# A change to a kernel

A Trainium2 kernel in raw Bass. Each change is traced through the code before it is run; then its result is given, and at the end why.

## The inputs

From the reference program:

~~~python
kernel_name = 'mk_gnn_preln_d4_gnn_r32_91e867'
~~~

The reference program's inputs, by name, type and shape:

~~~text
x: float32 [3125, 96]
src: int32 [100000]
dst: int32 [100000]
edge_attr_32: float32 [100000, 32]
edge_attr_96: float32 [100000, 96]
L1_gnn_W1: float32 [96, 96]
L1_gnn_b1: float32 [96]
L1_gnn_W2: float32 [96, 96]
L1_gnn_b2: float32 [96]
L1_gnn_W3: float32 [96, 96]
L1_gnn_b3: float32 [96]
L2_gnn_W1: float32 [96, 96]
L2_gnn_b1: float32 [96]
L2_gnn_W2: float32 [96, 96]
L2_gnn_b2: float32 [96]
L3_gnn_mW1: float32 [128, 96]
L3_gnn_mb1: float32 [96]
L3_gnn_mW2: float32 [96, 96]
L3_gnn_mb2: float32 [96]
L3_gnn_gW1: float32 [128, 96]
L3_gnn_gb1: float32 [96]
L3_gnn_gW2: float32 [96, 1]
L3_gnn_gb2: float32 [1]
L3_gnn_uW1: float32 [192, 96]
L3_gnn_ub1: float32 [96]
L3_gnn_uW2: float32 [96, 96]
L3_gnn_ub2: float32 [96]
L3_gnn_ln_g: float32 [96]
L3_gnn_ln_b: float32 [96]
~~~

## The kernel

This version passes the check below. Parts that the changes do not touch are left out, as marked.

~~~python
import concourse.bass as bass
from concourse import mybir
from contextlib import ExitStack
N = 3125
D = 96
DE = 32
E = 100000
NP = 125
NT = N // NP
EP = 128
GT = 8
NG = 98
ET = NG * GT
SUB = 4
NPAIR = ET // 2
CW = N + 3
BANK = 512
HOPS = 10
ALPHA = 0.1
BETA = 0.9
THETA = BETA ** HOPS + ALPHA * sum(BETA ** i for i in range(HOPS))
LIFT = 64.0
EPS = 1e-5
LOADS = 25
FAR = 8192.0
SPAN = 64
RING = 7
LAG = 2
KEPT = 6
SLOTS = 3
STEPS = 8191
WIN = 20
NW = -(-N // WIN)
WB = 4
WG = 12
ROUND = 12582912.0
WROW = 28
PAIRS = 65535
GROUPS = [(m, min(4, NT - m)) for m in range(0, NT, 4)]
CHUNKS = [(0, 8), (8, 16), (16, 22), (22, 25)]
F32 = mybir.dt.float32
F16 = mybir.dt.float16
BF16 = mybir.dt.bfloat16
I32 = mybir.dt.int32
ALU = mybir.AluOpType
ACT = mybir.ActivationFunctionType
AX = mybir.AxisListType.X
def spread(ap, n):
    return ap.unsqueeze(2).to_broadcast([ap.shape[0], ap.shape[1], n])
def within(nc, value, most):
    return nc.s_assert_within(value, 0, most, skip_runtime_bounds_check_because=
                              "the tables that the bounds are read from hold it in this range for any edges")
class Chain:
    def __init__(self, engine, sem):
        self.engine, self.sem, self.count = engine, sem, 0
    def __call__(self, instruction):
        self.count += 1
        instruction.then_inc(self.sem, 1)
        self.engine.wait_ge(self.sem, self.count)
def inverse_root(nc, link, act_in, act_out, dve, value, root, inv, tmp, nth):
    dve.sem_inc(act_in, 1)
    dve.wait_ge(act_out, nth)
    link(nc.vector.reciprocal(inv, root))
    link(nc.vector.tensor_tensor(tmp, inv, inv, ALU.mult))
    link(nc.vector.tensor_tensor(tmp, tmp, value, ALU.mult))
    link(nc.vector.tensor_scalar(tmp, tmp, -0.5, 1.5, ALU.mult, ALU.add))
    link(nc.vector.tensor_tensor(inv, inv, tmp, ALU.mult))
def normalize_relu(nc, link, act_in, act_out, dve, x, h, square, s, nth, relu=True):
    mean, var, root, inv, tmp = (s[:, i, :] for i in range(5))
    link(nc.vector.reduce_sum(mean, x, AX))
    link(nc.vector.tensor_scalar(mean, mean, 1.0 / D, None, ALU.mult))
    link(nc.vector.tensor_tensor(h, x, spread(mean, D), ALU.subtract))
    link(nc.vector.tensor_tensor(square, h, h, ALU.mult))
    link(nc.vector.reduce_sum(var, square, AX))
    link(nc.vector.tensor_scalar(var, var, 1.0 / D, EPS, ALU.mult, ALU.add))
    inverse_root(nc, link, act_in, act_out, dve, var, root, inv, tmp, nth)
    if relu:
        link(nc.vector.scalar_tensor_tensor(out=h, in0=h, scalar=0.0, in1=spread(inv, D),
                                            op0=ALU.max, op1=ALU.mult))
    else:
        link(nc.vector.tensor_tensor(h, h, spread(inv, D), ALU.mult))
class Memory:
    def __init__(self, nc, ctx, stage):
        self.nc, self.ctx, self.stage = nc, ctx, stage
    def sb(self, name, shape, dt):
        return self.ctx.enter_context(self.nc.sbuf_tensor(f"{self.stage}_{name}", shape, dt))
    def ps(self, name, shape, dt):
        return self.ctx.enter_context(self.nc.psum_tensor(f"{self.stage}_{name}", shape, dt))
    def sem(self, name):
        return self.ctx.enter_context(self.nc.semaphore(f"{self.stage}_{name}"))
def count_edges(nc, g, x, src, dst, dst_groups):
    with ExitStack() as ctx:
        m = Memory(nc, ctx, "cnt")
        work = g["work"]
        hot = [m.sb(f"hot{i}", [EP, 2 * BANK], F16) for i in range(2)]
        near = m.sb("near", [EP, 2 * BANK], F16)
        iota = work[:, 5 * BANK:5 * BANK + WIN * NT]
        pairs2 = work[:, 6 * BANK:6 * BANK + 256].rearrange("p (c i) -> p c i", i=2)
# ... lines 99 to 105 stand in the diff
        dst_i = low[:, 6000:6000 + ET].bitcast(I32)
        src_i = low[:, 6800:6800 + ET].bitcast(I32)
        src_f = low[:, 7600:7600 + ET]
        high = low[:, 8400:8400 + ET]
        starts = low[:, 9200:9200 + NW + 1]
        starts_far = low[:, 9400:9400 + NW + 1]
        groups_i = low[:NG, 0:1024].bitcast(I32)
        groups_f = low[:NG, 1024:2048]
        tmin = low[:NG, 2048:2048 + GT]
        tmax = low[:NG, 2064:2064 + GT]
        tile_no = low[:NG, 2110:2110 + GT]
        before = low[:, 2600:2728]
        lowest = low[:NG, 2560:2561]
        highest = low[:NG, 2561:2562]
        strides = low[:NG, 2562:2563]
        first = low[:NG, 2800:2800 + NW]
        last = low[:NG, 3000:3000 + NW]
        lo_part = low[:NG, 3200:3200 + NW]
        hi_part = low[:NG, 3400:3400 + NW]
        span = low[:, 3600:3606].rearrange("p (a c) -> p a c", a=2)
        in_lo = low[:NG, 10000:10000 + GT * NW].rearrange("p (j c) -> p j c", c=GT)
        in_hi = low[:NG, 12000:12000 + GT * NW].rearrange("p (j c) -> p j c", c=GT)
        tables_ps = m.ps("tables_ps", [128, 3, BANK], F32)
        sums = m.ps("sums", [128, WB, BANK], F32)
        table_ps = tables_ps[:, 0, :]
        wins_ps = tables_ps[:, 1, :]
        steps_ps = tables_ps[:, 2, :]
        loaded = m.sem("loaded"); made = m.sem("made"); chain = m.sem("chain")
        root_asked = m.sem("root_asked"); root_done = m.sem("root_done")
# ... lines 135 to 141 stand in the diff
        block = ctx.enter_context(nc.Block())
        def slot_parts(of, at):
            slot = within(nc, of.snap(at), BANK)
            return slot, [hot[i][:, bass.ds(slot, WIN * NT)] for i in range(2)], near[:, bass.ds(slot, 256)]
        def windows(of, i, n=WG, lows=False):
            row = wins[0:1, bass.ds(i * WROW, n + 1 + n if lows else n + 1)]
            _, got = nc.values_load_multi_w_load_instructions(
                row, engines=[of], min_val=0, max_val=NW * NPAIR,
                skip_runtime_bounds_check_because="the table is made on the chip from the numbers of pairs")
            return [v & PAIRS for v in got[0:n + 1]], got[n + 1:]
        @block.sync
        def _(sp):
            sp.dma_start(groups_i, dst_groups).then_inc(loaded, 16)
            sp.dma_start(src_i, src).then_inc(loaded, 16)
            sp.dma_start(dst_i, dst).then_inc(loaded, 16)
            sp.dma_start(g["x"][:, :, :], x.rearrange("(t p) d -> p t d", p=NP)).then_inc(loaded, 16)
        @block.gpsimd
        def _(pool):
            nc.gpsimd.iota(first, [[WIN, NW]], base=0, channel_multiplier=0,
                           allow_small_or_imprecise_dtypes=True).then_inc(made, 1)
            nc.gpsimd.iota(last, [[WIN, NW]], base=WIN - 1, channel_multiplier=0,
                           allow_small_or_imprecise_dtypes=True).then_inc(made, 1)
            nc.gpsimd.iota(tile_no, [[1, GT]], base=0, channel_multiplier=GT,
                           allow_small_or_imprecise_dtypes=True).then_inc(made, 1)
            nc.gpsimd.memset(ident[:, :], 0.0).then_inc(placed, 1)
            nc.gpsimd.memset(before, 1.0).then_inc(placed, 1)
            nc.gpsimd.memset(starts, 1.0).then_inc(placed, 1)
            nc.gpsimd.memset(starts_far, 1.0).then_inc(placed, 1)
            nc.gpsimd.memset(zeros, 0.0).then_inc(made, 1)
            pool.wait_ge(placed, 4)
            nc.gpsimd.affine_select(out=ident[:, :], in_=ident[:, :], compare_op=ALU.not_equal, fill=1.0,
                                    base=0, pattern=[[-1, 128]], channel_multiplier=1).then_inc(made, 1)
            nc.gpsimd.affine_select(out=before, in_=before, compare_op=ALU.is_gt, fill=0.0,
                                    base=0, pattern=[[1, 128]], channel_multiplier=-1).then_inc(made, 1)
            nc.gpsimd.affine_select(out=starts, in_=starts, compare_op=ALU.is_gt, fill=0.0,
# ... lines 177 to 183 stand in the diff
            nc.gpsimd.iota(pairs2, [[1, 128], [0, 2]], base=0, channel_multiplier=0,
# ... lines 185 to 200 stand in the diff
                empty(w, j % WB, min(WIN, N - w * WIN), bounds[j + 1])
            act.wait_ge(root_asked, 1)
            nc.scalar.activation(g["s"][:, 2, :], g["s"][:, 1, :], ACT.Sqrt).then_inc(root_done, 1)
        @block.vector
        def _(dve):
            link = Chain(dve, chain)
            dve.wait_ge(loaded, 64)
            dve.wait_ge(made, 11)
            link(nc.vector.tensor_copy(groups_f, groups_i))
            by_tile = groups_f.rearrange("p (c e) -> p c e", c=GT)
            link(nc.vector.tensor_reduce(tmin, by_tile, AX, ALU.min))
            link(nc.vector.tensor_reduce(tmax, by_tile, AX, ALU.max))
            wide = [NG, NW, GT]
            mins = tmin.unsqueeze(1).to_broadcast(wide)
            maxs = tmax.unsqueeze(1).to_broadcast(wide)
            link(nc.vector.tensor_tensor(in_lo, mins, spread(last, GT), ALU.is_le))
            link(nc.vector.tensor_tensor(in_hi, maxs, spread(first, GT), ALU.is_ge))
            link(nc.vector.tensor_tensor(in_lo, in_lo, in_hi, ALU.mult))
            link(nc.vector.tensor_copy(in_hi, in_lo))
            link(nc.vector.tensor_scalar(tile_no, tile_no, 1.0, None, ALU.add))
            numbers = tile_no.unsqueeze(1).to_broadcast(wide)
            link(nc.vector.tensor_tensor(in_hi, in_hi, numbers, ALU.mult))
            link(nc.vector.tensor_scalar(tile_no, tile_no, -(FAR + 1.0), None, ALU.add))
            link(nc.vector.tensor_tensor(in_lo, in_lo, numbers, ALU.mult))
            link(nc.vector.tensor_reduce(lo_part, in_lo, AX, ALU.min))
            nc.vector.tensor_reduce(hi_part, in_hi, AX, ALU.max).then_inc(parts, 1)
            link(nc.vector.tensor_reduce(lowest, tmin, AX, ALU.min))
            link(nc.vector.tensor_reduce(highest, tmax, AX, ALU.max))
            link(nc.vector.tensor_tensor(strides, highest, lowest, ALU.subtract))
            link(nc.vector.tensor_scalar(strides, strides, 1.0 / SPAN, 0.5 / SPAN - 0.5, ALU.mult, ALU.add))
            link(nc.vector.tensor_scalar(strides, strides, ROUND, -ROUND, ALU.add, ALU.add))
            link(nc.vector.tensor_scalar(strides, strides, 1.0, None, ALU.add))
            link(nc.vector.tensor_copy(src_f, src_i))
            link(nc.vector.tensor_scalar(high, src_f, 1.0 / NP, -(NP // 2) / NP, ALU.mult, ALU.add))
            link(nc.vector.tensor_scalar(high, high, ROUND, -ROUND, ALU.add, ALU.add))
            link(nc.vector.scalar_tensor_tensor(out=src_n[:, 0:ET], in0=high, scalar=-float(NP), in1=src_f,
                                                op0=ALU.mult, op1=ALU.add))
            codes = key[:, 0:ET]
            link(nc.vector.tensor_copy(codes, dst_i))
            link(nc.vector.scalar_tensor_tensor(out=codes, in0=codes, scalar=float(NT), in1=high,
                                                op0=ALU.mult, op1=ALU.add))
            link(nc.vector.memset(key[:, ET:ET + 2], -FAR))
            link(nc.vector.memset(src_n[:, ET:ET + 2], 0.0))
            link(nc.vector.memset(ones[:, :], 1.0))
            dve.wait_ge(turned, 1)
            for a, (w0, n) in enumerate(part_w):
                row = span[0:n, a, :]
                link(nc.vector.tensor_reduce(row[:, 0:1], wins_ps[0:n, 256 * a:256 * a + NG], AX, ALU.min))
                link(nc.vector.tensor_reduce(row[:, 1:2], wins_ps[0:n, 256 * a + 128:256 * a + 128 + NG], AX, ALU.max))
                link(nc.vector.tensor_scalar(row[:, 1:2], row[:, 1:2], 1.0, None, ALU.max))
                link(nc.vector.tensor_scalar(row[:, 0:1], row[:, 0:1], FAR, None, ALU.add))
                link(nc.vector.tensor_scalar(row[:, 2:3], row[:, 1:2], -1.0, None, ALU.add))
                link(nc.vector.tensor_tensor(row[:, 0:1], row[:, 0:1], row[:, 2:3], ALU.min))
                link(nc.vector.tensor_tensor(row[:, 1:2], row[:, 1:2], row[:, 0:1], ALU.subtract))
                link(nc.vector.tensor_scalar(row[:, 1:2], row[:, 1:2], 0.5, 0.25, ALU.mult, ALU.add))
                link(nc.vector.tensor_scalar(row[:, 1:2], row[:, 1:2], ROUND, -ROUND, ALU.add, ALU.add))
            dve.sem_inc(spans, 1)
            dve.wait_ge(rows, 1)
            table = wins[:, :].rearrange("a (w k) -> a w k", k=WROW)
            whole, left = NW // WG, NW % WG
            got = wins_ps[0:1, 0:NW + 1]
            low_of = wins_ps[0:1, 160:160 + NW]
            for k in range(WG + 1):
                nc.vector.tensor_copy(table[:, 0:whole, k:k + 1],
                                      got[:, k:k + 1 + WG * (whole - 1)][:, ::WG].unsqueeze(2))
            nc.vector.tensor_copy(table[:, 0:whole, WG + 1:2 * WG + 1],
                                  low_of[:, 0:WG * whole].rearrange("a (w k) -> a w k", k=WG))
            nc.vector.tensor_copy(table[:, whole, 0:left + 1], got[:, WG * whole:NW + 1])
            link(nc.vector.tensor_copy(table[:, whole, left + 1:2 * left + 1], low_of[:, WG * whole:NW]))
            steps = g["steps"][:, :].rearrange("a (n k) -> a n k", k=4)
            bounds = steps_ps[0:1, 0:NG + 1].unsqueeze(2)
            nc.vector.tensor_copy(steps[:, :, 0:1], bounds[:, 0:NG, :])
            nc.vector.tensor_copy(steps[:, :, 1:2], bounds[:, 1:NG + 1, :])
# ... lines 274 to 308 stand in the diff
            link(nc.vector.tensor_copy(g["indeg"][:, :], table_ps[0:NP, 0:NT]))
        @block.tensor
        def _(pe):
            pe.sem_inc(used, 2)
            for b in range(WB):
                pe.sem_inc(emptied[b], 1)
            pe.wait_ge(made, 11)
            pe.wait_ge(parts, 1)
            for a, (w0, n) in enumerate(part_w):
                nc.tensor.transpose(wins_ps[0:n, 256 * a:256 * a + NG], lo_part[:, w0:w0 + n], ident[0:NG, 0:NG])
                end = nc.tensor.transpose(wins_ps[0:n, 256 * a + 128:256 * a + 128 + NG], hi_part[:, w0:w0 + n],
                                          ident[0:NG, 0:NG])
            end.then_inc(turned, 1)
            pe.wait_ge(spans, 1)
            def row(to, column, matrix, start=True, stop=True):
                return nc.tensor.matmul(to, column, matrix, start=start, stop=stop)
            far = part_w[1][1]
            row(wins_ps[0:1, 0:NW + 1], span[:, 0, 1:2], starts, stop=False)
            row(wins_ps[0:1, 0:NW + 1], span[0:far, 1, 1:2], starts_far[0:far, :], start=False)
            row(wins_ps[0:1, 160:288], span[:, 0, 0:1], ident[:, :])
            row(wins_ps[0:1, 288:288 + far], span[0:far, 1, 0:1], ident[0:far, 0:far])
            row(steps_ps[0:1, 0:NG + 1], strides, before[0:NG, 0:NG + 1])
            row(steps_ps[0:1, 128:128 + NG], lowest, ident[0:NG, 0:NG]).then_inc(rows, 1)
            pe.wait_ge(tables, 1)
            at, upto, turn = (pe.alloc_register(k) for k in ("at", "upto", "turn"))
            pe.reg_mov(at, 0)
            pe.reg_mov(turn, 1)
            def gather(nth, b, begin, end):
                pe.reg_mov(upto, end)
                pe.wait_ge(emptied[b], nth)
                nc.tensor.matmul(sums[:, b, 0:WIN * NT], zeros[:, 0:128], zeros[:, 0:WIN * NT],
                                 start=True, stop=True)
                with pe.Fori(begin, upto):
                    slot, hots, nears = slot_parts(pe, at)
                    for i in range(2):
                        pe.wait_ge(ready[i], turn)
                        end_of_pair = nc.tensor.matmul(
                            sums[:, b, 0:WIN * NT], nears.rearrange("p (c i) -> p i c", i=2)[:, i, :], hots[i],
                            start=False, stop=True, skip_group_check=True)
                    end_of_pair.then_inc(used, 1)
                    pe.reg_add(turn, turn, 1)
                    pe.reg_mov(at, slot * -1 + BANK)
            with pe.Fori(0, NW // WG) as i:
                bounds, _ = windows(mybir.EngineType.PE, i)
                for j in range(WG):
                    gather(i * (WG // WB) + (j // WB + 1), j % WB, bounds[j], bounds[j + 1])
            bounds, _ = windows(mybir.EngineType.PE, NW // WG, NW % WG)
            for j in range(NW % WG):
                gather(NW // WG * (WG // WB) + (j // WB + 1), j % WB, bounds[j], bounds[j + 1])
            for b in range(WB):
                pe.wait_ge(emptied[b], NW // WG * (WG // WB) + 1 + (NW % WG + WB - 1 - b) // WB)
            for m0 in range(NT):
                for k in range(NT):
                    at = k * CW + m0 * NP
                    end = nc.tensor.matmul(table_ps[:, m0:m0 + 1], g["counts"][0:NP, at:at + 128], ones[:, :],
                                           start=(k == 0), stop=(k == NT - 1))
            end.then_inc(degrees, 1)
def power_iterations(nc, g):
    with ExitStack() as ctx:
        m = Memory(nc, ctx, "hop")
        counts, x, h, t, s, indeg = (g[k] for k in ("counts", "x", "h", "t", "s", "indeg"))
        half = [g["work"][0:NP, NT * 2 * D * i:NT * 2 * D * (i + 1)].rearrange("p (t d) -> p t d", t=NT)
                for i in range(2)]
        ones = m.sb("ones", [NP, 1], F16)
        outdeg = m.sb("outdeg", [NP, NT], F32)
        degin = m.sb("degin", [NP, NT], F32)
        rc = m.sb("rc", [NP, NT], F32)
        gain = m.sb("gain", [NP, NT], F32)
        sums = m.ps("sums", [128, 8, BANK], F32)
        set_up = m.sem("set_up"); chain = m.sem("chain"); degrees = m.sem("degrees")
        root_asked = m.sem("root_asked"); root_done = m.sem("root_done")
        value = m.sem("value"); high = m.sem("high"); split = m.sem("split"); scaled = m.sem("scaled")
        summed = m.sem("summed"); drained = m.sem("drained")
        block = ctx.enter_context(nc.Block())
        ngr = len(GROUPS)
        @block.scalar
        def _(act):
            def square_root(nth):
                act.wait_ge(root_asked, nth)
                nc.scalar.activation(s[:, 2, :], s[:, 1, :], ACT.Sqrt).then_inc(root_done, 1)
# ... lines 389 to 401 left out
        def _(dve):
# ... lines 403 to 414 left out
            for q, (m0, n) in enumerate(GROUPS):
                dve.wait_ge(high, q + 1)
                nc.vector.tensor_tensor(half[0][:, m0:m0 + n, D:2 * D], t[:, m0:m0 + n, :],
                                        half[0][:, m0:m0 + n, 0:D], ALU.subtract).then_inc(split, 1)
# ... lines 419 to 425 left out
            dve.sem_inc(drained, 2)
            dve.wait_ge(drained, 2)
            def hop(done, to):
                for q, (m0, n) in enumerate(GROUPS):
# ... lines 430 to 439 left out
                    nc.vector.tensor_tensor(half[to][:, m0:m0 + n, D:2 * D], v, half[to][:, m0:m0 + n, 0:D],
                                            ALU.subtract).then_inc(split, 1)
# ... lines 442 to 450 left out
        def _(pe):
# ... lines 452 to 457 left out
            def hop(done, frm):
                for q, (m0, n) in enumerate(GROUPS):
                    g0 = 4 * ((q + frm) % 2)
                    pe.wait_ge(drained, done + (q + 1))
                    for i in range(n):
                        for k in range(NT):
                            if q == 0 and i == 0 and k % 4 == 0:
                                pe.wait_ge(split, done + (k // 4 + 1))
                            at = k * CW + (m0 + i) * NP
                            last = nc.tensor.matmul(sums[:, g0 + i, 0:2 * D], counts[0:NP, at:at + 128],
# ... lines 468 to 472 left out
def transpose_counts(nc, g, stage):
    with ExitStack() as ctx:
# ... lines 475 to 484 left out
        def _(dve):
            nc.vector.tensor_copy(ident[:, :], g["ident"][0:NP, 0:NP]).then_inc(made, 1)
            for c, (a, b, n) in enumerate(chunks):
                dve.wait_ge(full, c + 1)
                got = near[0:NP, c % 4, 0:512].rearrange("p (n w) -> p n w", w=128)[:, 0:n, 0:NP]
                if a is None:
# ... lines 491 to 496 left out
        def _(act):
            for c, (a, b, n) in enumerate(chunks):
                if a is not None:
# ... lines 500 to 504 left out
        def _(pe):
            pe.wait_ge(made, 1)
            for c, (a, b, n) in enumerate(chunks):
                if c >= 4:
                    pe.wait_ge(near_out, c - 3)
                    pe.wait_ge(far_out, c - 3 if chunks[c - 4][0] is not None else far_chunks)
                if a is not None:
                    far_chunks = c + 1
                for i in range(n):
                    at = 128 * i
                    if a is None:
                        last = nc.tensor.transpose(near[0:NP, c % 4, at:at + NP],
                                                   counts[:, b + i, (b + i) * NP:(b + i + 1) * NP], ident[:, :])
                    else:
                        nc.tensor.transpose(near[0:NP, c % 4, at:at + NP],
                                            counts[:, a, (b + i) * NP:(b + i + 1) * NP], ident[:, :])
                        last = nc.tensor.transpose(far[0:NP, c % 4, at:at + NP],
                                                   counts[:, b + i, a * NP:(a + 1) * NP], ident[:, :])
                last.then_inc(full, 1)
def convolutions(nc, g, weights, biases):
    with ExitStack() as ctx:
        m = Memory(nc, ctx, "conv")
        counts, x, h, t, s, indeg = (g[k] for k in ("counts", "x", "h", "t", "s", "indeg"))
        parts = g["work"][0:NP, 0:NT * 3 * D].bitcast(BF16).rearrange("p (t d) -> p t d", t=NT)
        hT = g["work"][0:D, NT * 3 * D:NT * 3 * D + 2000].bitcast(F32).rearrange("p (i w) -> p i w", i=2)
# ... lines 530 to 566 left out
        def _(dve):
# ... lines 568 to 572 left out
            for c in range(3):
                for q, (m0, n) in enumerate(GROUPS):
# ... lines 575 to 580 left out
                    nc.vector.tensor_tensor(h[:, m0:m0 + n, :], t[:, m0:m0 + n, :], parts[:, m0:m0 + n, 0:D],
                                            ALU.subtract).then_inc(rest, 1)
                    dve.wait_ge(second, k + 1)
                    nc.vector.tensor_tensor(parts[:, m0:m0 + n, 2 * D:3 * D], h[:, m0:m0 + n, :],
                                            parts[:, m0:m0 + n, D:2 * D], ALU.subtract).then_inc(split, 1)
# ... lines 586 to 600 left out
        def _(pe):
            pe.wait_ge(loaded, 96)
            for c in range(3):
# ... lines 604 to 628 left out
                for q, (m0, n) in enumerate(GROUPS):
# ... lines 630 to 634 left out
                    for i in range(n):
                        for j in range(NT):
                            if q == 0 and i == 0 and j % 4 == 0:
                                pe.wait_ge(split, c * ngr + j // 4 + 1)
                            at = j * CW + (m0 + i) * NP
                            last = nc.tensor.matmul(sums[:, 4 * (q % 2) + i, 0:3 * D], counts[0:NP, at:at + 128],
                                                    parts[:, j, :], start=(j == 0), stop=(j == NT - 1))
                    last.then_inc(summed, 1)
def group_steps(nc, g, of, group):
    _, (begin, end, base) = nc.values_load_multi_w_load_instructions(
        g["steps"][0:1, group * 4:group * 4 + 3], engines=[of], min_val=0, max_val=NG * (N // SPAN + 1),
        skip_runtime_bounds_check_because="the table is made on the chip from node numbers up to N")
    return begin & STEPS, end & STEPS, base
def message_layer(nc, g, src, dst, edges, w1, b1, w2, b2):
    with ExitStack() as ctx:
# ... lines 650 to 652 left out
        src_i = m.sb("src_i", [EP, ET], I32)
        dst_i = m.sb("dst_i", [EP, ET], I32)
        dst_f = m.sb("dst_f", [EP, ET], F32)
        iota = m.sb("iota", [EP, N + SPAN], F32)
# ... lines 657 to 692 left out
        def _(pool):
            nc.gpsimd.iota(iota[:, :], [[1, N + SPAN]], base=0, channel_multiplier=0,
# ... lines 695 to 698 left out
            for group in range(NG):
                r = group % RING
                pool.wait_ge(group_done, group + 1)
                for k in range(GT):
                    at = group * GT + k
                    nc.gpsimd.indirect_dma_start(
                        out=rows[:, r, k, :], out_offset=None, in_=table,
                        in_offset=bass.IndirectOffsetOnAxis(ap=src_i[:, at:at + 1], axis=0),
                    ).then_inc(rows_ready[r], 16)
        @block.scalar
        def _(act):
# ... lines 710 to 719 left out
            for q, (m0, n) in enumerate(GROUPS):
# ... lines 721 to 723 left out
                nc.scalar.activation(hid[:, q % 2, 0:n * NP], sums[0:D, 2 + q % 2, 0:n * NP], ACT.Relu,
                                     bias=b1_sb[:, 0:1]).then_inc(hidden_out, 1)
# ... lines 726 to 728 left out
        def _(dve):
# ... lines 730 to 734 left out
            def add_edges(group):
                turn, r = divmod(group, RING)
                dve.wait_ge(edge_ready[r], 16 * (turn + 1))
                dve.wait_ge(rows_ready[r], 16 * GT * (turn + 1))
                nc.vector.tensor_tensor(rows[:, r, :, :], rows[:, r, :, :], edge[:, r, :, :],
                                        ALU.add).then_inc(added, 1)
            def sum_messages(group):
                begin, end, base = group_steps(nc, g, mybir.EngineType.DVE, group)
                with dve.Fori(begin, end) as step:
                    at = within(nc, base + (step - begin) * SPAN, N)
                    nodes = iota[:, bass.ds(at, SPAN)].unsqueeze(1).to_broadcast([EP, GT, SPAN])
                    targets = dst_f[:, group * GT:(group + 1) * GT].unsqueeze(2).to_broadcast([EP, GT, SPAN])
                    nc.vector.tensor_tensor(onehot[:, :, :], nodes, targets, ALU.is_equal).then_inc(onehot_ready, 1)
                    to = aggT[:, bass.ds(at, SPAN)]
# ... lines 749 to 751 left out
                dve.sem_inc(group_done, 1)
# ... lines 753 to 767 left out
        def _(pe):
            pe.sem_inc(added, RING)
            pe.sem_inc(group_done, RING)
            pe.sem_inc(step_added, 1)
# ... lines 772 to 778 left out
            for group in range(NG):
                begin, end, _ = group_steps(nc, g, mybir.EngineType.PE, group)
                pe.wait_ge(sent, group + 1)
                with pe.Fori(begin, end) as step:
# ... lines 783 to 801 left out
def gated_layer(nc, g, src, dst, edges_T, mw1, mb1, mw2, mb2, gw1, gb1, gw2, gb2, uw1, ub1, uw2, ub2, ln_g, ln_b, out):
    with ExitStack() as ctx:
        m = Memory(nc, ctx, "gate")
        x, h, s = g["x"], g["h"], g["s"]
        src_i = m.sb("src_i", [EP, ET], I32)
        dst_i = m.sb("dst_i", [EP, ET], I32)
        dst_f = m.sb("dst_f", [EP, ET], F32)
        iota = m.sb("iota", [EP, N + SPAN], F32)
# ... lines 810 to 856 left out
        def _(sp):
# ... lines 858 to 870 left out
            for k in range(4):
                at = 2 * D * k
                sp.dma_start(we[DE * k:DE * (k + 1), at:at + D], mw1[D:D + DE, :]).then_inc(loaded, 16)
                sp.dma_start(we[DE * k:DE * (k + 1), at + D:at + 2 * D], gw1[D:D + DE, :]).then_inc(loaded, 16)
# ... lines 875 to 891 left out
        def _(pool):
            nc.gpsimd.memset(we[:, :], 0.0).then_inc(cleared, 1)
            nc.gpsimd.iota(iota[:, :], [[1, N + SPAN]], base=0, channel_multiplier=0,
# ... lines 895 to 900 left out
            for group in range(NG):
# ... lines 902 to 904 left out
                for k in range(GT):
                    at = group * GT + k
                    nc.gpsimd.indirect_dma_start(
                        out=rows[:, r, k, :], out_offset=None, in_=table,
                        in_offset=bass.IndirectOffsetOnAxis(ap=src_i[:, at:at + 1], axis=0),
                    ).then_inc(rows_ready[r], 16)
            wide = [NP, NT, D]
            nc.gpsimd.tensor_tensor(t[:, :, :], h[:, :, :], ub2_sb[:, :].unsqueeze(1).to_broadcast(wide),
                                    ALU.add).then_inc(biased, 1)
            nc.gpsimd.tensor_tensor(x[:, :, :], x[:, :, :], shift_sb[:, :].unsqueeze(1).to_broadcast(wide),
                                    ALU.add).then_inc(biased, 1)
        @block.scalar
        def _(act):
# ... lines 918 to 935 left out
            def open_gates(group):
                act.wait_ge(gate_sum, group + 1)
                nc.scalar.activation(gate[:, group % 3, :], gate[:, group % 3, :], ACT.Tanh, scale=0.5,
                                     bias=gb2_sb[:, 0:1]).then_inc(gate_out, 1)
            for turn in range(NG + 1):
                if turn < NG:
                    activate(turn)
                if turn:
                    open_gates(turn - 1)
            for q, (m0, n) in enumerate(GROUPS):
# ... lines 946 to 948 left out
                nc.scalar.activation(hid[:, q % 2, 0:n * NP], sums[0:D, q % 2, 0:n * NP], ACT.Gelu,
                                     bias=ub1_sb[:, 0:1]).then_inc(hidden_out, 1)
# ... lines 951 to 953 left out
        def _(dve):
# ... lines 955 to 967 left out
            def add_edges(group):
                turn, r = divmod(group, RING)
                dve.wait_ge(rows_ready[r], 16 * GT * (turn + 1))
# ... lines 971 to 982 left out
            def add_total(slot, nth):
                to = aggT[:, bass.ds(within(nc, dve.snap(stretch[slot]), N), SPAN)]
                upto = dve.snap(due[slot])
                dve.wait_ge(step_added, nth)
                dve.wait_ge(step_summed, upto)
                nc.vector.scalar_tensor_tensor(out=to, in0=total[slot], scalar=0.5, in1=to,
                                               op0=ALU.mult, op1=ALU.add).then_inc(step_added, 1)
            def make_onehots(group):
                slot = group % LAG
                dve.wait_ge(gate_out, group + 1)
                begin, end, base = group_steps(nc, g, mybir.EngineType.DVE, group)
                with dve.Fori(begin, end) as step:
                    add_total(slot, step + 1)
                    at = within(nc, base + (step - begin) * SPAN, N)
                    dve.reg_mov(stretch[slot], at)
                    dve.reg_mov(due[slot], step + 2)
                    nodes = iota[:, bass.ds(at, SPAN)].unsqueeze(1).to_broadcast([EP, GT, SPAN])
# ... lines 1000 to 1002 left out
                    nc.vector.tensor_tensor(hot, nodes, targets, ALU.is_equal).then_inc(onehot_made, 1)
# ... lines 1004 to 1006 left out
                dve.sem_inc(group_done, 1)
                return end
            stretch = [dve.alloc_register(f"stretch{i}") for i in range(LAG)]
            due = [dve.alloc_register(f"due{i}") for i in range(LAG)]
            dve.wait_ge(joined_out, 2)
            for slot in range(LAG):
                dve.reg_mov(stretch[slot], N)
                dve.reg_mov(due[slot], 1)
                link(nc.vector.memset(total[slot], 0.0))
            for turn in range(NG + 2):
                if turn < NG:
                    add_edges(turn)
                if 0 < turn <= NG:
                    sum_gates(turn - 1)
                if turn > 1:
                    steps = make_onehots(turn - 2)
# ... lines 1023 to 1025 left out
            dve.sem_inc(all_summed, 1)
# ... lines 1027 to 1043 left out
            for m0, m1 in CHUNKS:
                d, wide = h[:, m0:m1, :], [NP, m1 - m0, D]
                link(nc.vector.tensor_tensor(d, d, spread(inv[:, m0:m1], D), ALU.mult))
                link(nc.vector.tensor_tensor(d, d, scale_sb[:, :].unsqueeze(1).to_broadcast(wide), ALU.mult))
                nc.vector.tensor_tensor(x[:, m0:m1, :], x[:, m0:m1, :], d, ALU.add).then_inc(written, 1)
        @block.tensor
        def _(pe):
            pe.sem_inc(step_summed, 1)
            pe.sem_inc(step_added, 1)
# ... lines 1053 to 1076 left out
            def mix_edges(group):
# ... lines 1078 to 1080 left out
                b, wide, split = 3 * (group % 2), 4 * 2 * D, BANK // 2
                for half, bank, to, frm, end in ((0, b, 0, 0, BANK), (0, b + 1, 0, BANK, wide),
                                                 (1, b + 1, split, 0, split), (1, b + 2, 0, split, wide)):
                    last = nc.tensor.matmul(sums[:, bank, to:to + end - frm], edge[:, group % SLOTS, half, :],
                                            we[:, frm:end], start=True, stop=True)
                last.then_inc(edge_mixed, 1)
            def sum_messages(group):
                begin, end, _ = group_steps(nc, g, mybir.EngineType.PE, group)
                pe.wait_ge(rows_used, group + 1)
                with pe.Fori(begin, end) as step:
# ... lines 1091 to 1098 left out
            for turn in range(NG + 2):
                if turn + 1 < NG:
                    mix_edges(turn + 1)
                if turn > 1:
                    sum_messages(turn - 2)
# ... lines 1104 to 1124 left out
def build(nc, x, src, dst, dst_groups, weights, biases, edges_96, edges_32, l2, l3, out, probe=None):
    with ExitStack() as ctx:
# ... lines 1127 to 1133 left out
        with ExitStack() as dense:
            m = Memory(nc, dense, "dense")
            g["counts"] = m.sb("counts", [128, NT * CW], F16)
            g["work"] = m.sb("work", [128, 2 * NT * 2 * D], F16)
            g["work32"] = g["work"][:, :].bitcast(F32)
# ... lines 1139 to 1141 left out
            with nc.sbuf_tensor("dense_t", [NP, NT, D], F32) as t:
                g["t"] = t
                transpose_counts(nc, g, "turn")
# ... lines 1145 to 1156 left out
def kernel(**inputs):
# ... lines 1158 to 1164 left out
    arrays = {
        "x": np.asarray(inputs["x"]),
        "src": np.ascontiguousarray(src.reshape(ET, EP).T),
        "dst": np.ascontiguousarray(dst.reshape(ET, EP).T),
# ... lines 1169 to 1184 left out
~~~

## The check

Each version is built for the chip and then run in the instruction-level simulator with its race detector on. The run must end, and the outputs must be finite and agree with the reference within bounds. A version can fail by a data race, a semaphore race, a deadlock, NaN or inf, wrong values, a read of memory that it has not written, or a refusal by the build. The simulator fills memory that was never written with NaN and refuses most reads of bytes that still belong to an earlier tile.

## Change 1, to the kernel above

~~~diff
--- before.py
+++ after.py
@@ -99,7 +99,8 @@
         zeros = work[:, 8 * BANK + 16:9 * BANK + 16]
         key = m.sb("key", [EP, ET + 2], F32)
         src_n = m.sb("src_n", [EP, ET + 2], F16)
-        start_at = m.sb("start_at", [EP, NW], F32)
+        start_at = m.sb("start_at", [EP, NW + 2], F32)
+        own = work[:, 2 * NT * D:2 * NT * D + 4 * (ET + 2)].bitcast(F32).rearrange("p (a c) -> p a c", a=2)
         wins = m.sb("wins", [1, (NW // WG + 1) * WROW], I32)
         ones = m.sb("ones", [NP, 1], F16)
         low = g["counts"][:, :].bitcast(F32)
@@ -135,7 +136,7 @@
         parts = m.sem("parts"); turned = m.sem("turned"); spans = m.sem("spans"); rows = m.sem("rows")
         tables = m.sem("tables"); placed = m.sem("placed"); degrees = m.sem("degrees")
         ready = [m.sem(f"ready{i}") for i in range(2)]
-        used = m.sem("used")
+        used = m.sem("used"); shifted = m.sem("shifted")
         emptied = [m.sem(f"emptied{b}") for b in range(WB)]
         ident = g["ident"]
         part_w = [(0, 128), (128, NW - 128)]
@@ -177,7 +178,7 @@
                                     base=0, pattern=[[1, NW + 1]], channel_multiplier=-1).then_inc(made, 1)
             nc.gpsimd.affine_select(out=starts_far, in_=starts_far, compare_op=ALU.is_gt, fill=0.0,
                                     base=-128, pattern=[[1, NW + 1]], channel_multiplier=-1).then_inc(made, 1)
-            nc.gpsimd.iota(start_at[:, :], [[-WIN * NT, NW]], base=0, channel_multiplier=0,
+            nc.gpsimd.iota(start_at[:, :], [[-WIN * NT, NW + 2]], base=0, channel_multiplier=0,
                            allow_small_or_imprecise_dtypes=True).then_inc(made, 1)
             nc.gpsimd.iota(iota, [[1, WIN * NT]], base=0, channel_multiplier=0,
                            allow_small_or_imprecise_dtypes=True).then_inc(made, 1)
@@ -185,16 +186,23 @@
                            allow_small_or_imprecise_dtypes=True).then_inc(made, 1)
         @block.scalar
         def _(act):
-            def empty(w, b, wide, end):
+            def shift_keys(w, j):
+                nc.scalar.activation(own[:, j % 2, :], key[:, :], ACT.Identity,
+                                     bias=start_at[:, bass.ds(w, 1)]).then_inc(shifted, 1)
+            def empty(w, b, wide, end, j=None):
                 act.wait_ge(used, end + 2)
+                if j is not None:
+                    shift_keys(w + 2, j)
                 to = g["counts"][0:NP, :].rearrange("p (h w) -> p h w", w=CW)[:, :, bass.ds(w * WIN, wide)]
                 got = sums[0:NP, b, 0:WIN * NT].rearrange("p (t h) -> p h t", h=NT)[:, :, 0:wide]
                 nc.scalar.activation(to, got, ACT.Copy).then_inc(emptied[b], 1)
             act.wait_ge(tables, 1)
+            for j in range(2):
+                shift_keys(j, j)
             with act.Fori(0, NW // WG) as i:
                 bounds, _ = windows(mybir.EngineType.Activation, i)
                 for j in range(WG):
-                    empty(i * WG + j, j % WB, WIN, bounds[j + 1])
+                    empty(i * WG + j, j % WB, WIN, bounds[j + 1], j)
             bounds, _ = windows(mybir.EngineType.Activation, NW // WG, NW % WG)
             for j in range(NW % WG):
                 w = NW - NW % WG + j
@@ -274,35 +282,34 @@
             link(nc.vector.tensor_copy(steps[:, :, 2:3], steps_ps[0:1, 128:128 + NG].unsqueeze(2)))
             nc.vector.memset(g["counts"][:, :].rearrange("p (t w) -> p t w", w=CW)[:, :, N:CW], 0.0).then_inc(tables, 1)
             dve.wait_ge(tables, 1)
-            at, tile, band, upto, turn = (dve.alloc_register(k) for k in ("at", "tile", "band", "upto", "turn"))
+            at, tile, upto, turn = (dve.alloc_register(k) for k in ("at", "tile", "upto", "turn"))
             dve.reg_mov(at, 0)
             dve.reg_mov(turn, 1)
-            def compare(w, begin, end, lo):
+            def compare(w, j, begin, end, lo):
                 dve.reg_mov(tile, lo)
-                dve.reg_mov(band, w)
                 dve.reg_mov(upto, end)
+                dve.wait_ge(shifted, w + 1)
                 with dve.Fori(begin, upto):
                     dve.wait_ge(used, turn)
                     slot, hots, nears = slot_parts(dve, at)
                     now = within(nc, dve.snap(tile), ET - 1)
                     low = src_n[:, bass.ds(now, 2)].unsqueeze(1).to_broadcast([EP, 128, 2])
                     nc.vector.tensor_tensor(nears.rearrange("p (c i) -> p c i", i=2), pairs2, low, ALU.is_equal)
-                    base = start_at[:, bass.ds(within(nc, dve.snap(band), NW - 1), 1)]
-                    nc.vector.tensor_scalar(hots[0], iota, key[:, 0:ET][:, bass.ds(now, 1)], base,
-                                            ALU.subtract, ALU.is_equal).then_inc(ready[0], 1)
-                    code = key[:, 1:ET + 1][:, bass.ds(now, 1)]
+                    codes = own[:, j % 2, :]
+                    nc.vector.tensor_scalar(hots[0], iota, codes[:, 0:ET][:, bass.ds(now, 1)], None,
+                                            ALU.is_equal).then_inc(ready[0], 1)
+                    code = codes[:, 1:ET + 1][:, bass.ds(now, 1)]
                     dve.reg_add(turn, turn, 1)
                     dve.reg_mov(tile, now + 2)
                     dve.reg_mov(at, slot * -1 + BANK)
-                    nc.vector.tensor_scalar(hots[1], iota, code, base,
-                                            ALU.subtract, ALU.is_equal).then_inc(ready[1], 1)
+                    nc.vector.tensor_scalar(hots[1], iota, code, None, ALU.is_equal).then_inc(ready[1], 1)
             with dve.Fori(0, NW // WG) as i:
                 bounds, lows = windows(mybir.EngineType.DVE, i, lows=True)
                 for j in range(WG):
-                    compare(i * WG + j, bounds[j], bounds[j + 1], lows[j])
+                    compare(i * WG + j, j, bounds[j], bounds[j + 1], lows[j])
             bounds, lows = windows(mybir.EngineType.DVE, NW // WG, NW % WG, lows=True)
             for j in range(NW % WG):
-                compare(NW - NW % WG + j, bounds[j], bounds[j + 1], lows[j])
+                compare(NW - NW % WG + j, j, bounds[j], bounds[j + 1], lows[j])
             normalize_relu(nc, link, root_asked, root_done, dve, g["x"][:, :, :], g["h"][:, :, :],
                            g["work32"][0:NP, NT * D:2 * NT * D].rearrange("p (t d) -> p t d", d=D), g["s"], 1)
             dve.wait_ge(degrees, 1)
~~~

### Trace

**Step 1. Hunks in order.**
- Line 99: `start_at` grows from `NW` to `NW + 2` columns. A new view `own` covers `work[:, 2*NT*D : 2*NT*D + 4*(ET+2)]`, read as F32 in two halves.
- Line 135: new semaphore `shifted`.
- Line 177: the iota that fills `start_at` gets `NW + 2` columns.
- Line 185 (ACT): `shift_keys(w, j)` writes `own[:, j % 2, :]` from `key` plus a bias column and increments `shifted`. Two calls run before the loop, and one inside each looped `empty`, for `w + 2`.
- Line 274 (DVE): `band` and `base` go. `compare` takes `j`, waits on `shifted`, reads `own[:, j % 2, :]`, and uses one-op `tensor_scalar`.

**Step 2. Where does `own` lie?** NT = 25, D = 96, ET = 784. It starts at F16 column 4800 and spans 4·786 = 3144 columns, to 7944. Half 0 is 4800..6372 and half 1 is 6372..7944. `work` has 2·25·2·96 = 9600 columns, so the view fits, and byte 9600 is aligned for F32. The other views of `work` here are `iota` 2560..3060, `pairs2` 3072..3328 and `zeros` 4112..4624, none of which touches it. One later user remains: `normalize_relu` gets `g["work32"][0:NP, NT * D:2 * NT * D]`, F32 columns 2400..4800, which is F16 columns 4800..9600. That contains all of `own` on partitions 0..124. Ordering at that hand-over is taken up in step 7.

**Step 3. Loop counts and bias indices.** NW = ceil(3125/20) = 157, NW // WG = 13, NW % WG = 1. The looped windows are 0..155 and the tail is window 156. Prologue shifts are 0 and 1. Window 0 issues shift 2, window 78 issues shift 80, and window 155 issues shift 157. `start_at` has columns 0..158, so column 157 exists and is written. The iota still gives one increment of `made`, so `made >= 11` is unchanged. There are 158 shifts in all.

**Step 4. Are the shift inputs ready and the operands legal?** ACT passes `act.wait_ge(tables, 1)` first. The increment of `tables` is on a DVE memset issued after the linked writes of `key` (codes and the `-FAR` columns) and after `dve.wait_ge(made, 11)`, which covers `start_at`. Both inputs are therefore ordered. ACTIVATE computes func(scale·in + bias) with a `[P,1]` bias per partition, and SBUF F32 is legal. Codes reach 3125·25 = 78125 (the padding edges), below 2^24, so the sums are exact integers. `Identity` as a segment has slope 1 and an exact offset, so equality against integer `iota` survives. The old test was (iota − key) against −500w; the new one is iota against key − 500w, which is the same equation. The `-FAR` code stays negative and matches nothing.

**Step 5. Does `compare` read the right half, after it is written?** Window w reads `own[:, j % 2]` with w = 12i + j; 12 is even, so j and w have the same parity. Shift w + 2 is issued with the j of window w, again the same parity. `dve.wait_ge(shifted, w + 1)` needs shifts 0..w, all from ACT in order. Window 0 needs 1, window 78 needs 79, and window 156 needs 157, whose last shift is number 156, issued by window 154 (j = 10) into half 0. The tail reads half 0. The right bytes are there before the first read.

**Step 6. Can a shift overwrite a half still being read?** Shift w + 2 runs after `act.wait_ge(used, end + 2)`. `used` starts at 2 and gains one per finished pair, so all pairs of window w are done in PE. PE waited for `ready[0]` and `ready[1]` at each turn, and the second DVE `tensor_scalar` increments `ready[1]` after its read of `own`. Could a window have no pairs? The DVE code clamps the upper tile to at least 1 and the lower to at most upper − 1, then rounds 0.5·1 + 0.25 = 0.75 to 1, so every window has a pair. There is also no cycle: shift w + 2 needs only window w, and window w + 1 already has its shift. The main loop is closed by the `used` wait.

**Step 7. What orders shift 157 against the later writer of the same bytes?** Window 155 has j = 11, so ACT writes half 1, F16 columns 6372..7944, and raises `shifted` from 157 to 158. No DVE wait asks for 158: the largest is `shifted >= 157` in window 156. After that window DVE enters `normalize_relu`: mean, scale, subtract into `h`, then `link(nc.vector.tensor_tensor(square, h, h, ALU.mult))`. `square` covers F16 columns 4800..9600 on 125 partitions, so it writes over half 1.

Is there an indirect path? In window 156 DVE waits `used >= turn`. PE's pairs there follow `gather(40, 0, ...)`, which needs `emptied[0] >= 40`. That is the initial 1 plus 39 windows 0, 4, ..., 152, so it covers ACT only up to emptying window 152. The emptying of window 155 goes to `emptied[3]`, which PE waits for only after the last gather, before the degree matmuls. DVE waits `degrees` only after `normalize_relu`. The handshake with ACT inside it, `dve.sem_inc(act_in, 1)` in `inverse_root`, comes after `square` and the reduction that reads it.

So the ACT write of shift 157 and the DVE write of `square` (and its read by `reduce_sum(var, square, AX)`) have no ordering. DVE usually comes later, since ACT needs roughly a microsecond and DVE first runs window 156 and passes over 2400 elements, but that is timing only. The Trainium architecture overview states that engines run in parallel and synchronize only through semaphores.

**Step 8. Remaining places.** Half 0 meets `square` safely: shift 156 is covered by `shifted >= 157`, and DVE's own reads of it are covered by the `link` waits of `normalize_relu` before `square`. Register `band` has no remaining use. `shifted` is incremented by ACT alone, so its waits are unambiguous. `own` adds no SBUF, and `start_at` grows by 8 bytes per partition.

**Step 9. Weighing.** Addresses, values, parity and the waits of the main loop hold. The superfluous last shift, number 157, writes bytes that `square` reuses with no wait between ACT and DVE. The simulated values would probably still be right because of timing, so the likely first failure is the race detector reporting an ACT write against a DVE write in `work`.

Verdict before the run: it fails with a data race (chance of passing: 13 in 100).

### Result

The version failed with a data race.

~~~text
RaceCondition: Single-core race (core 0)
WRITE(dense_work) without proper synchronization with prior op WRITE(dense_work) which is Activation instruction #313, but this WRITE is only synchronized with Activation instructions through #311.
Prior Instruction I-343 : ACT Activation out=[dt.float32@dense_work_set+3186:[[4800, 128], [1, 786]]] in=[dt.float32@cnt_key_set:[[786, 128], [1, 786]], dt.float32@cnt_start_at_set:R[Activation_tmp_341][[159, 128], [1, 1]], 1, 0] func=ActivationFunctionType.Identity  update:S[cnt_shifted]++1
Current Instruction I-1285 : DVE TensorTensor wait:S[cnt_chain]>=50 out=[dt.float32@dense_work_set+2400:[[4800, 125], [1, 2400]]] in=[dt.float32@all_h_set:[[2400, 125], [1, 2400]], dt.float32@all_h_set:[[2400, 125], [1, 2400]]] op=AluOpType.mult  update:S[cnt_chain]++1
~~~

## Trying a fix

Step 7 found this: Activation #313 (I-343) is shift 157 into `own` half 1, and DVE I-1285 is the `square` write, ordered only through #311. The repair must make DVE wait for all 2 + 156 = 158 = `NW + 1` increments of `shifted` before `normalize_relu`.

~~~diff
--- before.py
+++ after.py
@@ -311,4 +311,5 @@
             for j in range(NW % WG):
                 compare(NW - NW % WG + j, j, bounds[j], bounds[j + 1], lows[j])
+            dve.wait_ge(shifted, NW + 1)
             normalize_relu(nc, link, root_asked, root_done, dve, g["x"][:, :, :], g["h"][:, :, :],
                            g["work32"][0:NP, NT * D:2 * NT * D].rearrange("p (t d) -> p t d", d=D), g["s"], 1)
~~~

Reaching 158 requires shift 157 to have completed, so `square` then follows every ACT write of `own`. The count is exact: two shifts before the loop and 13 * 12 inside it. No cycle arises, since shift 157 needs only the pairs of window 155, which DVE has already issued. What remains is a later fault hidden behind this one, for which the printed code gives no sign. Chance of passing: 90 in 100.

The patched version passed the check.

The run confirms that the wait for 158 orders shift 157 before `square`; the patched version was not run on a chip. The patch cures the fault and keeps the change whole. "The repair must make DVE wait" before `normalize_relu` is too strong: a wait just before `square`, or leaving out shift 157, would also do. Given up is the permitted overlap of that shift with the first passes of `normalize_relu`.

## Why change 1 failed

The rule is the Trainium skill's, on the page "Trainium Architecture — The Big Picture": engines run in parallel and synchronize only through semaphores. Before the change ACT wrote nothing to `work` in this stage: DVE took its offset from `start_at` itself, so `square` met no write of another engine.

The hazard is therefore real on a chip. A shift that lands after the write of `square` and before `reduce_sum(var, square, AX)` has read it would corrupt the squares behind the variance. DVE's earlier passes over 2400 elements probably leave time; not run.

The trace in hindsight. The trace's verdict was right, and by the reported cause. Step 7 decided it. Its count of 40 for `emptied[0]` (1 plus windows 0, 4, ..., 152, which are 39) holds, so PE gives no order past window 152.

Step 4's "slope 1 and an exact offset" is an inference; the Trainium skill's page "ScalarE: Activation LUTs" lists `identity` with a generation budget of 1 ULP. Step 7's "DVE usually comes later" is a timing estimate.

The result settles the race on half 1. The patched version keeps the shifted keys, so its pass also supports the value argument of step 4 in the simulator.

To carry over. When an engine prefetches ahead into a buffer that aliases memory used later, count the fills against the reads: a fill that no consumer waits for must be left out, or be ordered, directly or through other semaphores, before another engine next uses those bytes.
